# A change to a kernel

A Trainium2 kernel in raw Bass. Each change is traced through the code before it is run; then its result is given, and at the end why.

## The inputs

From the reference program:

~~~python
kernel_name = 'mk_decoder_postln_d1_seqx_r8_d3d1ed'
~~~

The reference program's inputs, by name, type and shape:

~~~text
x: float32 [64, 64, 256]
ctx_2048: float32 [64, 64, 256]
L0_attn_qkv_w: float32 [768, 256]
L0_attn_qkv_b: float32 [768]
L0_attn_out_w: float32 [256, 256]
L0_attn_out_b: float32 [256]
L0_attn_alibi_slopes: float32 [16]
L0_xattn_Wh: float32 [2, 128, 128]
L0_xattn_wg_w: float32 [256, 256]
L0_xattn_wo_w: float32 [256, 256]
L0_xattn_gn_gamma: float32 [256]
L0_xattn_gn_beta: float32 [256]
L0_ffn_gate_w: float32 [64, 256]
L0_ffn_experts_w1: float32 [64, 176, 256]
L0_ffn_experts_w2: float32 [64, 256, 176]
L0_ffn_shared_gate_up: float32 [704, 256]
L0_ffn_shared_down: float32 [256, 352]
~~~

## The kernel

This version passes the check below. Parts that the changes do not touch are left out, as marked.

~~~python
from contextlib import ExitStack
import math
import numpy as np
import concourse.bass as bass
from concourse import mybir
F32 = mybir.dt.float32
BF16 = mybir.dt.bfloat16
I32 = mybir.dt.int32
U32 = mybir.dt.uint32
ACT = mybir.ActivationFunctionType
ALU = mybir.AluOpType
AX = mybir.AxisListType.X
P = 128
B, S, D = 64, 64, 256
T = B * S
NT = T // P
# ... lines 17 to 19 left out
E, I, K = 64, 176, 6
# ... lines 21 to 33 left out
ORD = NT + 1
# ... lines 35 to 37 left out
PER_TILE = {"pt_ready": 2, "pt_evac": 2, "w1_copied": 4, "w2_copied": 4, "h_ready": 2, "gu_ready": 2, "uplace_done": 2, "page_steps": len(PAGE)}
IM = 128
IR = I - IM
IQ = 64
W1 = 2 * (IM + IQ)
UW = W1 + 2 * D
QUAD_CREDIT = {"ux_evac": 4, "silu_done": 5, "y_evac": 6}
CREDIT = 6
def decoder_layer(nc, a, out):
    listd = nc.dram_tensor("expert_rows", ((BLOCKS + 1) * P, ROW), F32, kind="Internal").ap()
    yd = nc.dram_tensor("expert_results", (T * K, D), F32, kind="Internal").ap()
    with ExitStack() as ctx:
        def sb(name, shape, dt=F32):
            return ctx.enter_context(nc.sbuf_tensor(name, shape, dt))
        sems = {}
        def sem(name):
            if name not in sems:
                sems[name] = ctx.enter_context(nc.semaphore(name))
            return sems[name]
        def ev(name, t):
            n = PER_TILE.get(name, 1)
            return sem(name), (t + 1 + CREDIT) * n
        def paged(step, t):
            return sem("page_steps"), (t + CREDIT) * len(PAGE) + PAGE.index(step) + 1
        def clipped(name, t):
            return ev(name, min(t, NT - 1) if isinstance(t, int) else t)
        def half(name, t, h):
            return sem(name), (t + CREDIT) * 2 + h + 1
        def credit(eng, *names):
            for name in names:
                eng.sem_inc(sem(name), QUAD_CREDIT.get(name, CREDIT) * PER_TILE.get(name, 1))
        def drain(lags, ways, since, until=None):
            deep = -(-max(l for l, _ in lags) // ways) * ways
            for s in range(NT + since, NT + (deep if until is None else until)):
                for l, f in lags:
                    if 0 <= s - l < NT:
                        f((s - l) // ways, (s - l) % ways)
        def tiles(eng, lags, ways=2, until=None):
            deep = -(-max(l for l, _ in lags) // ways) * ways
            for s in range(deep):
                for l, f in lags:
                    if s - l >= 0:
                        f((s - l) // ways, (s - l) % ways)
            with eng.Fori(0, (NT - deep) // ways) as i:
                for r in range(ways):
# ... lines 83 to 88 stand in the diff
            return sem(name), q + 1 + QUAD_CREDIT[name]
        def quads(eng, lags, looked_up=(), table=None, per=1, top=1 << 12):
            deep = 4
            looped = eng.value_load(looped_n[0:1, 0:1], min_val=T * K // P // 8 - deep // 2, max_val=BLOCKS // 8 - deep // 2)
            def words_of(q):
                return [eng.value_load(table[0:1, bass.ds(q * per + v, 1)], min_val=0, max_val=top - 1) for v in range(per)]
            def run(k_of, wanted, words=None, then=None):
                for s in range(2):
                    of_lag = {l: words[l][s] for l in words} if words else {}
                    for n, (l, f) in enumerate(lags):
                        if wanted(s - l):
                            k, u = k_of(s - l), (s - l) % 2
                            if f in looked_up:
                                if l not in of_lag:
                                    of_lag[l] = words_of(2 * k + u)
                                f(k, u, *of_lag[l])
                            else:
                                f(k, u)
                        if n == 0 and then is not None:
                            then(s)
            for g in range(deep // 2):
                run(lambda x: (x + 2 * g) // 2, lambda x: x + 2 * g >= 0)
            ahead = {}
            for l in sorted({l for l, f in lags if f in looked_up}):
                ahead[l] = []
                for n in range(2 * per):
                    reg = eng.alloc_register()
                    ahead[l].append(reg)
                    eng.reg_load(reg, table[0:1, (deep - l) * per + n:(deep - l) * per + n + 1])
            with eng.Fori(0, looped) as i:
                if looked_up:
                    words = {l: [[eng.snap(ahead[l][r * per + v], min_val=0, max_val=top - 1) for v in range(per)]
                                 for r in range(2)] for l in ahead}
                    def load_ahead(s):
                        for l in ahead:
                            for n in range(s * per, (s + 1) * per):
                                eng.reg_load(ahead[l][n], table[0:1, bass.ds(i * (2 * per) + (deep - l + 2) * per + n, 1)])
                    run(lambda x: i + (deep + x) // 2, lambda x: True, words, load_ahead)
                else:
                    run(lambda x: i + (deep + x) // 2, lambda x: True)
            for g in range(deep // 2):
                run(lambda x: looped + (deep + x + 2 * g) // 2, lambda x: x + 2 * g < 0)
        consts = {}
        def const(name, src, shape, dt=F32):
            consts[name] = (sb("c_" + name, shape, dt), src)
# ... lines 134 to 160 left out
        places = const("places", a["places"], [P, NT, K])
# ... lines 162 to 172 left out
        xall = sb("xall", [P, NT, D])
        arena = sb("arena", [P, NT * 2 * P + 10816])
# ... lines 175 to 181 left out
        xtall = part([NT, 2, P])
# ... lines 183 to 196 left out
        for name in ("ln1", "gn", "ln2", "ln3"):
# ... lines 198 to 200 left out
        shift = {(name, u): (sb(f"{name}_nm{u}", [P, 1]), sb(f"{name}_sh{u}", [P, 1]))
                 for name in ("ln1", "gn", "ln2", "ln3") for u in range(2)}
        for u in range(2):
            ln["ln3", 2 + u] = ln["gn", u]
            shift["ln3", 2 + u] = shift["gn", u]
# ... lines 206 to 225 left out
        wsum, winv = (sb(n, [P, NT]) for n in ("wsum", "winv"))
        weights = sb("weights", [P, NT, K])
        pair_ve, pair_nm, pair_rs, pair_sh = ([sb(f"pair_{n}{u}", [P, 2]) for u in range(2)] for n in ("ve", "nm", "rs", "sh"))
        fill, after, offset, need, jump, base, place, current = (
            sb(n, [P, E]) for n in ("fill", "after", "offset", "need", "jump", "base", "place", "current"))
        pages = [sb(f"pages{u}", [P, E]) for u in range(2)]
        taken_now, kept_pages = (sb(n, [P, E]) for n in ("taken_now", "kept_pages"))
        hits, hit_pages = (part([NT, NT])[0:E] for i in range(2))
# ... lines 234 to 239 left out
        taken_of, is_taken, count_of, nth = (spare[1][0:E, i * NT:(i + 1) * NT] for i in range(4))
        page_list, starts = (spare[1][0:E, 4 * NT + i * ORD:4 * NT + (i + 1) * ORD] for i in range(2))
        pages_of = spare[1][0:E, 4 * NT + 2 * ORD:4 * NT + 2 * ORD + E]
        cum_t = spare[1][0:E, 4 * NT + 2 * ORD + E:4 * NT + 2 * ORD + E + 1]
# ... lines 244 to 268 left out
        x_used[0] = NT * 2 * P
# ... lines 270 to 295 left out
        ps_taken = psum[0:E, 4, 0:NT]
# ... lines 297 to 319 left out
        def two(stage):
            return lambda k, u: stage(2 * k + u // 2, u % 2)
# ... lines 322 to 333 left out
        def _(sp):
# ... lines 335 to 343 left out
            def fill(k, u):
# ... lines 345 to 347 left out
                if isinstance(k, int) and 2 <= 2 * k + u < 6:
# ... lines 349 to 354 left out
            tiles(sp, [(0, load_a), (0, fill), (6, load_b)])
# ... lines 356 to 359 left out
            sp.wait_ge(*ev("s_ready", NT - 1))
            tiles(sp, [(0, load_c)], ways=4)
            prime(sp, "out_st0", "out_st1", "out_st2", "out_st3")
            sp.wait_ge(*ev("zw_ready", NT - 1))
# ... lines 364 to 405 left out
            tiles(sp, [(0, load_e)], ways=4)
        @block.tensor
        def _(pe):
# ... lines 409 to 413 left out
            def project_v(k, u):
# ... lines 415 to 418 left out
                if isinstance(t, int) and t == 1:
# ... lines 420 to 440 left out
            def prob_transpose(h):
                def stage(k, u):
                    t = 2 * k + u
                    if h == 0:
                        pe.wait_ge(*ev("exp_done", t))
                    pe.wait_ge(*half("pt_evac", t + h - 1, 1 - h))
                    for g in range(4):
                        g2 = 4 * h + g
                        q = pe.transpose(ps_pt[:, g, :], prob[u][:, 2 * g2:2 * g2 + 2, :]
                                         .rearrange("p a s -> p (a s)"), ident[:])
                    q.then_inc(sem("pt_ready"), 1)
                return stage
# ... lines 453 to 460 left out
            def scores(k, u):
# ... lines 462 to 466 left out
                if not isinstance(t, int) or t > 6:
# ... lines 468 to 502 left out
            def b_mix(k, u):
# ... lines 504 to 506 left out
                if isinstance(t, int) and t == 0:
# ... lines 508 to 522 left out
            tiles(pe, [(0, project_v), (0, project_qk), (7, b_scores), (5, b_transpose), (1, prob_transpose(0)), (6, b_mix),
                       (3, out_project), (0, scores), (1, prob_transpose(1)), (2, out_transpose), (1, attend)])
            pe.wait_ge(*ev("ln1_sum", NT - 1))
            pe.wait_ge(sem("late_consts"), n_late)
            pe.wait_ge(*ev("a_kept", NT - 1))
# ... lines 528 to 531 left out
            def c_z_gate(k, u):
                t = 4 * k + u
                pe.wait_ge(*ld("cn_ld", k, u))
                pe.wait_ge(*ev("w_evac", t - 1))
# ... lines 536 to 541 left out
                q.then_inc(sem("zw_ready"), 1)
            def c_out(k, u):
                t = 2 * k + u
                pe.wait_ge(*ev("z_evac", t))
                pe.wait_ge(*ev("gn_done", t - 1))
                for h in range(RH):
                    q = pe.matmul(ps_co[:, h * P:(h + 1) * P], zt[u][:, h, :], wh[:, h, :], start=True, stop=True)
                q.then_inc(sem("co_ready"), 1)
            def c_transpose(k, u):
                t = 2 * k + u
                pe.wait_ge(*ev("gn_done", t))
                pe.wait_ge(*ev("yt_done", t - 1))
                for c in range(2):
                    q = pe.transpose(ps_ct[:, c, :], ln["gn", u][5][:, c * P:(c + 1) * P], ident[:])
                q.then_inc(sem("ct_ready"), 1)
            def c_project(k, u):
                t = 2 * k + u
                pe.wait_ge(*ev("gt_done", t))
                pe.wait_ge(*ev("xsh_done", t - 4))
                for c in range(2):
                    q = pe.matmul(ps_cr, gt[u][:, c, :], wo[:, c, :], start=c == 0, stop=c == 1)
                q.then_inc(sem("cr_ready"), 1)
            def x2_transpose(k, u):
                t = 4 * k + u
                pe.wait_ge(*ev("ln2_done", t))
                pe.wait_ge(*ev("x2t_evac", t - 1))
                for c in range(2):
                    q = pe.transpose(ps_x2t[:, c, :], row[u][:, c * P:(c + 1) * P], ident[:])
                q.then_inc(sem("x2t_ready"), 1)
            def router(k, u):
                t = 2 * k + u
                pe.wait_ge(*ev("x2t_evac", t))
                pe.wait_ge(*ev("rank_read", t - 1))
                for c in range(2):
                    q = pe.matmul(ps_lg, x2t[u][:, c, :], wgate[:, c, :], start=c == 0, stop=c == 1)
                q.then_inc(sem("lg_ready"), 1)
            def ranks(k, u):
                t = 2 * k + u
                pe.wait_ge(*ev("mask_done", t))
                for ps, w in ((ps_before, tri), (ps_total, ones)):
                    q = pe.matmul(ps, w[:], chosen[u][:], start=True, stop=True)
                q.then_inc(sem("rank_ready"), 1)
            def shared_up(g):
                ps = (ps_g, ps_u)[g]
                def stage(k, u):
# ... lines 587 to 592 stand in the diff
                            col = g * SH + SE[m]
                            q = pe.matmul(ps[:, m, :], sgu[:, c, col:col + P], x2t[u][:, c, :],
                                          start=c == 0, stop=c == 1)
                    q.then_inc(sem("gu_ready"), 1)
                return stage
            def shared_down(k, u):
                t = 2 * k + u
                pe.wait_ge(*ev("sh_done", t))
                pe.wait_ge(*ev("xsh_done", t - 1))
                pe.wait_ge(*clipped("ln2_sum", t + 3))
# ... lines 603 to 626 stand in the diff
                q = 2 * k + u
                pe.wait_ge(*quad("silu_done", q))
                pe.wait_ge(*quad("y_evac", q - 1))
                pe.wait_ge(*ev("w2_copied", q))
                for v in range(4):
                    pe.matmul(ps_uy[:, v, :], uhm[:, 4 * u + v, :], uw[:, 4 * u + v, 2 * (IM + IQ) + D:UW],
                              start=True, stop=False)
                for v in range(4):
                    own = slice(v % 2 * IQ, v % 2 * IQ + IR)
                    m = pe.matmul(ps_uy[:, v, :], uhr[own, 2 * u + v // 2, :], uw[own, 4 * u + v, 2 * (IM + IQ):2 * (IM + IQ) + D],
                                  start=False, stop=True)
                m.then_inc(sem("y_ready"), 1)
            def b_up(k, u):
                q = 2 * k + u
                pe.wait_ge(*quad("ux_evac", q))
                pe.wait_ge(*quad("silu_done", q - 1))
                pe.wait_ge(*ev("w1_copied", q))
                for j in range(2):
                    for c in range(2):
                        for h in range(2):
                            v = 2 * j + h
                            m = pe.matmul(ps_hr[h * IQ:(h + 1) * IQ, j * P:(j + 1) * P],
                                          uw[:, 4 * u + v, c * (IM + IQ) + IM:(c + 1) * (IM + IQ)],
                                          uxt[:, 8 * u + 2 * v + c, :], start=c == 0, stop=c == 1)
                m.then_inc(sem("h_ready"), 1)
                for v in range(4):
                    for c in range(2):
                        m = pe.matmul(ps_hm[:, v * P:(v + 1) * P], uw[:, 4 * u + v, c * (IM + IQ):c * (IM + IQ) + IM],
                                      uxt[:, 8 * u + 2 * v + c, :], start=c == 0, stop=c == 1)
                m.then_inc(sem("h_ready"), 1)
            def b_x_t(k, u):
                q = 2 * k + u
                pe.wait_ge(sem(f"ur_ld{u}"), 64 * (k + 1))
                pe.wait_ge(*quad("ux_evac", q - 1))
                for v in range(4):
                    for c in range(2):
                        m = pe.transpose(ps_ux[:, v // 2, (2 * (v % 2) + c) * P:(2 * (v % 2) + c + 1) * P],
                                         ur[:, 4 * u + v, c * P:(c + 1) * P], ident[:])
                m.then_inc(sem("ux_ready"), 1)
            quads(pe, [(1, b_x_t), (4, b_down), (2, b_up)])
        @block.scalar
        def _(act):
            load_consts(act, "qkv_consts", qkv_consts[1:])
            load_consts(act, "bias_consts", bias_consts)
            act.preload_act_table(ACT.Exp)
            credit(act, "v_evac", "ln1_done", "gn_done", "ln2_done", "ln3_done", "q_evac", "exp_done", "pt_evac", "ot_evac", "xbt_evac", "z_evac", "w_evac", "yt_done",
                   "x2t_evac", "lg_evac", "ntop_done", "wexp_done", "tope_done", "th_done",
# ... lines 674 to 678 left out
            def load_xt(k, u):
                t = 2 * k + u
                if not isinstance(t, int) or t >= 2:
# ... lines 682 to 703 left out
            def pt_evac(h):
                def stage(k, u):
                    t = 2 * k + u
                    if h == 0:
                        act.wait_ge(*ev("o_ready", t - 2))
                    act.wait_ge(*half("pt_ready", t, h))
                    act.activation(pt[u][:, 4 * h:4 * h + 4, :], ps_pt, ACT.Copy).then_inc(sem("pt_evac"), 1)
                return stage
            def v_evac(k, u):
# ... lines 713 to 715 left out
                if isinstance(t, int) and t == 1:
# ... lines 717 to 735 left out
            tiles(act, [(2, v_evac), (3, exps), (2, q_evac), (7, xbt_evac), (3, pt_evac(0)), (0, load_xt), (6, apply1),
                        (3, pt_evac(1)), (4, ot_evac)])
            act.wait_ge(sem("late_consts"), n_late)
            def z_evac(k, u):
# ... lines 740 to 742 left out
                act.activation(zt[u][:], ps_z, ACT.Copy).then_inc(sem("z_evac"), 1)
            def w_evac(k, u):
# ... lines 745 to 747 left out
                act.activation(wt[u][:], ps_w, ACT.Relu).then_inc(sem("w_evac"), 1)
            def group_apply(k, u):
                t = 2 * k + u
                act.wait_ge(*ev("ct_ready", t - 2))
                act.wait_ge(*ev("pair_done", t))
                act.activation(ln["gn", u][5][:], ps_co, ACT.Identity, bias=pair_sh[u][:, 0:1],
                               scale=pair_rs[u][:, 0:1]).then_inc(sem("gn_done"), 1)
            def apply2(k, u):
                t = 4 * k + u
                act.wait_ge(*ev("scattered", t - 4))
                act.wait_ge(*ev("xsh_done", t - 4))
                act.activation(row[u][:, D + K:ROW], slot(places, t), ACT.Copy)
                act.wait_ge(*ev("pair_done", t + 2))
                own = u % 2
                act.activation(row[u][:, 0:D], ln["ln2", u % 2][0][:], ACT.Identity, bias=pair_sh[own][:, 1:2],
                               scale=pair_rs[own][:, 1:2]).then_inc(sem("ln2_done"), 1)
            def scale_shift(k, u):
                t = 2 * k + u
                act.wait_ge(*ev("ct_ready", t))
                act.wait_ge(*ev("gt_done", t - 2))
                for c in range(2):
                    q = act.activation(yt[u][:, c, :], ps_ct[:, c, :], ACT.Identity, bias=beta[:, c:c + 1],
                                       scale=gamma[:, c:c + 1])
                q.then_inc(sem("yt_done"), 1)
            def x2t_evac(k, u):
                t = 2 * k + u
                act.wait_ge(*ev("x2t_ready", t))
                act.wait_ge(*ev("gu_ready", t - 2))
                act.activation(x2t[u][:], ps_x2t, ACT.Copy).then_inc(sem("x2t_evac"), 1)
            def lg_evac(k, u):
                t = 2 * k + u
                act.wait_ge(*ev("lg_ready", t))
                act.wait_ge(*ev("rest_done", t - 2))
                act.activation(lg[u][:, 0:E], ps_lg, ACT.Copy).then_inc(sem("lg_evac"), 1)
            def top6_negative(k, u):
                t = 2 * k + u
                act.wait_ge(*ev("top_done", t))
                act.wait_ge(*ev("wexp_done", t - 2))
                act.activation(ntop[u][:], top[u][:, 0:1], ACT.Copy, scale=-1.0).then_inc(sem("ntop_done"), 1)
            def w_exp(k, u):
                t = 2 * k + u
                act.wait_ge(*ev("ntop_done", t))
                act.activation(slot(weights, t), top[u][:, 0:K], ACT.Exp, bias=ntop[u][:],
                               accum_out=wsum[:, bass.ds(t, 1)]).then_inc(sem("wexp_done"), 1)
            def top6_float(k, u):
                t = 4 * k + u
                act.wait_ge(*ev("topi_done", t))
                act.activation(row[u][:, D:D + K], topi[u % 2][:, 0:K], ACT.Copy).then_inc(sem("tope_done"), 1)
            def th_g(k, u):
                t = 2 * k + u
# ... lines 798 to 806 stand in the diff
            def load_rows(k, u, *pages_of_two):
                q = 2 * k + u
                act.wait_ge(*ev("ux_ready", q - 2))
                act.wait_ge(*ev("uplace_done", q - 2))
                settle(act)
                for v in range(4):
                    word = pages_of_two[v // 2]
                    page = word >> 8 if v % 2 else word & 255
                    act.dma_start(ur[:, 4 * u + v, :], listd[bass.ds(page * P, P), :]).then_inc(sem(f"ur_ld{u}"), 16)
            def y_evac(k, u):
                act.wait_ge(*ev("y_ready", 2 * k + u))
                act.wait_ge(sem(f"y_out{u}"), 64 * k + 16)
                act.activation(uy[:, 4 * u:4 * u + 2, :], ps_uy[:, 0:2, :], ACT.Copy)
                act.activation(uy[:, 4 * u + 2:4 * u + 4, :], ps_uy[:, 2:4, :], ACT.Copy).then_inc(sem("y_evac"), 1)
            def silu(k, u):
                q = 2 * k + u
                act.wait_ge(*ev("y_ready", q - 2))
                act.wait_ge(*half("h_ready", q, 0))
                act.activation(uhr[:, 2 * u:2 * u + 2, :], ps_hr.rearrange("p (b n) -> p b n", b=2), ACT.Silu)
                act.wait_ge(*half("h_ready", q, 1))
                act.activation(uhm[:, 4 * u:4 * u + 4, :], ps_hm.rearrange("p (b n) -> p b n", b=4), ACT.Silu)\
                   .then_inc(sem("silu_done"), 1)
            quads(act, [(0, load_rows), (4, y_evac), (2, silu)], (load_rows,), order, 2, 1 << 16)
            def apply3(k, u):
                act.wait_ge(*stored("out_st", k, u))
                norm_apply("ln3", 4 * k + u, u, ln["ln3", u][0][:])
            def store_e(k, u):
                t = 4 * k + u
                act.wait_ge(*ev("ln3_done", t))
                act.dma_start(out[rows(t), :], ln["ln3", u][5][:]).then_inc(sem(f"out_st{u}"), 16)
            tiles(act, [(0, apply3), (0, store_e)], ways=4)
            for u in range(4):
                act.wait_ge(sem(f"out_st{u}"), 16 * (NT // 4 + 1))
        @block.gpsimd
        def _(pool):
            pool.memset(eps[:, 0:1], LN_EPS).then_inc(sem("pool_const"), 1)
            pool.memset(eps[:, 1:2], GN_EPS).then_inc(sem("pool_const"), 1)
            pool.memset(mhalf[:], -0.5).then_inc(sem("pool_const"), 1)
            pool.memset(minus[:], -1.0).then_inc(sem("pool_const"), 1)
            for h in range(2):
                pool.dma_start(junk[0:1, 12 + h:13 + h], a["ident"][0:1, h:h + 1]).then_inc(sem(f"y_out{h}"), 16)
            pool.wait_ge(sem("pool_const"), 4)
            credit(pool, "xnb_done", "ln1_rstd", "ln3_rstd", "scattered", "ln1_var", "ln3_var", "ln1_pow", "ln3_pow",
                   "pair_pow")
            pool.wait_ge(sem("first_consts"), n_first)
            def rstd(name, col, ways=2):
                def stage(k, u):
                    t = ways * k + u
                    _, _, mv, ve, rs, _ = ln[name, u]
                    pool.wait_ge(*ev(name + "_mv", t))
                    pool.tensor_tensor(ve[:], mv[:, 1:2], eps[:, col:col + 1], ALU.add).then_inc(sem(name + "_var"), 1)
                    pool.wait_ge(*ev(name + "_var", t))
                    pool.wait_ge(*ev(name + "_done", t - ways))
                    pool.tensor_tensor(rs[:], ve[:], mhalf[:], ALU.pow)
                    nm, sh_ = shift[name, u]
                    pool.tensor_tensor(nm[:], mv[:, 0:1], minus[:], ALU.mult).then_inc(sem(name + "_pow"), 1)
                    pool.wait_ge(*ev(name + "_pow", t))
                    pool.tensor_tensor(sh_[:], nm[:], rs[:], ALU.mult).then_inc(sem(name + "_rstd"), 1)
                return stage
# ... lines 866 to 870 left out
            tiles(pool, [(0, add_bias), (2, rstd("ln1", 0))])
            pool.wait_ge(sem("filled"), 16 * 2 * NT)
# ... lines 873 to 881 left out
            def scatter(k, u):
                t = 4 * k + u
                if isinstance(t, int) and NT - 4 <= t <= NT - 3:
# ... lines 885 to 895 left out
            tiles(pool, [(1, pair), (5, scatter), (6, scatter_end)], ways=4)
# ... lines 897 to 906 left out
            tiles(pool, [(0, rstd("ln3", 0, 4))], ways=4)
        @block.vector
        def _(dve):
# ... lines 910 to 920 left out
            credit(dve, "k_evac", "s_read", "max_done", "centred", "rinv_done", "o_norm", "ln1_sum",
# ... lines 922 to 924 left out
                   "rank_read", "dest_done", "sg_done", "sh_done", "xsh_done", "xb_kept", "a_kept", "ux_evac", "w1_copied", "w2_copied",
# ... lines 926 to 933 left out
            def norm_stats(name, t, u, src, ways=2):
                norm_sums(name, t, u, src)
                norm_mean(name, t, u, ways)
            def norm_sums(name, t, u, src):
                dve.bn_stats(ln[name, u][1][:], src).then_inc(sem(name + "_stat"), 1)
            def norm_mean(name, t, u, ways=2):
                _, st, mv, _, _, _ = ln[name, u]
                dve.wait_ge(*ev(name + "_stat", t))
                dve.wait_ge(*ev(name + "_done", t - ways))
# ... lines 943 to 999 left out
            def keep_a(k, u):
# ... lines 1001 to 1003 left out
                if isinstance(t, int) and t == 0:
# ... lines 1005 to 1007 left out
            tiles(dve, [(0, k_evac), (7, keep_a), (6, mxt_evac), (0, softmax), (3, residual1), (1, o_inverse), (3, sums1), (1, o_norm),
# ... lines 1009 to 1034 left out
            def pair_in(name, col, ahead):
                def stage(k, u):
                    t = 4 * k + u
                    own = (u + ahead) % 2
                    mv = ln[name, u % 2][2]
                    dve.wait_ge(*ev(name + "_mv", t))
                    dve.wait_ge(*ev("pair_pow", t + ahead - 2))
                    dve.tensor_scalar(pair_ve[own][:, col:col + 1], mv[:, 1:2], (GN_EPS, LN_EPS)[col], None, ALU.add)\
                       .then_inc(sem(name + "_ve"), 1)
                    dve.wait_ge(*ev("pair_done", t + ahead - 2))
                    dve.tensor_scalar(pair_nm[own][:, col:col + 1], mv[:, 0:1], -1.0, None, ALU.mult)\
                       .then_inc(sem(name + "_nm"), 1)
                return stage
# ... lines 1048 to 1052 left out
            def pair_shift(k, u):
                pair_product(4 * k + u, u % 2)
            def group_sums(k, u):
                t = 2 * k + u
                dve.wait_ge(*ev("co_ready", t))
                norm_sums("gn", t, u, ps_co)
            def group_mean(k, u):
                norm_mean("gn", 2 * k + u, u)
            def gated(k, u):
                t = 2 * k + u
                dve.wait_ge(*ev("yt_done", t))
                dve.wait_ge(*ev("w_evac", t))
                dve.wait_ge(*ev("cr_ready", t - 2))
                dve.tensor_tensor(gt[u][:], yt[u][:], wt[u][:], ALU.mult).then_inc(sem("gt_done"), 1)
            def residual2(k, u):
                t = 2 * k + u
                r = ln["ln2", u][0]
# ... lines 1070 to 1072 left out
            def sums2(k, u):
                t = 2 * k + u
                dve.wait_ge(*ev("ln2_sum", t))
                norm_sums("ln2", t, u, ln["ln2", u][0][:])
            def mean2(k, u):
                norm_mean("ln2", 2 * k + u, u)
            def top6(k, u):
                t = 2 * k + u
                dve.wait_ge(*ev("lg_evac", t))
                dve.wait_ge(*ev("wexp_done", t - 2))
                settle(dve)
                dve.max(top[u][:], lg[u][:, 0:E]).then_inc(sem("top_done"), 1)
            def top6_only(k, u):
# ... lines 1086 to 1088 left out
            def top6_index(k, u):
# ... lines 1090 to 1093 left out
            def top6_out(k, u):
# ... lines 1095 to 1098 left out
            def top6_mask(k, u):
# ... lines 1100 to 1103 left out
            def page_offsets(k, u):
# ... lines 1105 to 1109 left out
            def page_need(k, u):
                dve.wait_ge(*ev("rank_read", 2 * k + u))
                dve.tensor_scalar(need[:], after[:], float(P), float(P), ALU.is_gt, ALU.mult).then_inc(sem("page_steps"), 1)
            def page_start(k, u):
# ... lines 1114 to 1116 left out
            def page_filled(k, u):
                dve.tensor_tensor(fill[:], after[:], need[:], ALU.subtract).then_inc(sem("page_steps"), 1)
            def page_beyond(k, u):
                if isinstance(k, int) and NT - 3 <= 2 * k + u <= NT - 2:
                    pair_product(2 * k + u + 3, (u + 1) % 2)
                dve.wait_ge(*paged("start", 2 * k + u))
                dve.scalar_tensor_tensor(jump[:], offset[:], float(CHOSEN + P), pages[u][:], ALU.is_ge, ALU.mult)                   .then_inc(sem("page_steps"), 1)
            def page_taken(k, u):
                t = 2 * k + u
                dve.scalar_tensor_tensor(taken_now[:], after[:], float(P), pages[u][:], ALU.is_gt, ALU.mult)\
                   .then_inc(sem("page_steps"), 1)
            def page_base(k, u):
                t = 2 * k + u
                dve.wait_ge(*paged("beyond", t))
                dve.scalar_tensor_tensor(base[:], current[:], float(P), jump[:], ALU.add, ALU.max).then_inc(sem("page_steps"), 1)
            def page_place(k, u):
                dve.wait_ge(*paged("base", 2 * k + u))
                dve.tensor_tensor(place[:], offset[:], base[:], ALU.add).then_inc(sem("page_steps"), 1)
            def page_moved(k, u):
                t = 2 * k + u
                dve.wait_ge(*paged("taken", t))
                dve.tensor_tensor(current[:], current[:], taken_now[:], ALU.max).then_inc(sem("page_steps"), 1)
            def page_kept(k, u):
                t = 2 * k + u
                dve.wait_ge(*paged("taken", t))
                dve.scalar_tensor_tensor(kept_pages[:], taken_now[:], ident[:, bass.ds(t, 1)], kept_pages[:], ALU.mult, ALU.add)\
                   .then_inc(sem("page_steps"), 1)
            def page_top(k, u):
                dve.wait_ge(*paged("place", 2 * k + u))
                settle(dve)
                dve.max(top_place[:], place[:]).then_inc(sem("page_steps"), 1)
            def destinations(k, u):
                t = 4 * k + u
                dve.wait_ge(*paged("top", t))
                dve.wait_ge(*ev("scattered", t - 4))
                dve.tensor_scalar(dest[u][:], top_place[:, 0:K], float(-CHOSEN - P), None, ALU.add).then_inc(sem("dest_done"), 1)
            def shared_gate(k, u):
                t = 2 * k + u
                dve.wait_ge(*ev("th_done", t))
                dve.wait_ge(*ev("sh_done", t - 2))
                dve.scalar_tensor_tensor(sg[u], th[u], 1.0, ps_g, ALU.add, ALU.mult).then_inc(sem("sg_done"), 1)
            def shared_mul(k, u):
                t = 2 * k + u
                dve.wait_ge(*ev("sg_done", t))
                dve.wait_ge(*ev("gu_ready", t))
                dve.wait_ge(*ev("sd_ready", t - 2))
                dve.scalar_tensor_tensor(sh[u], sg[u], 0.5, ps_u, ALU.mult, ALU.mult).then_inc(sem("sh_done"), 1)
            def add_shared(k, u):
                t = 4 * k + u
# ... lines 1166 to 1180 stand in the diff
                q.then_inc(sem("tab"), 1)
                dve.wait_ge(sem("tab"), steps[0])
            dve.wait_ge(sem("taken_ready"), 1)
            done(dve.tensor_copy(taken_of, ps_taken))
            done(dve.tensor_scalar(is_taken, taken_of, 0.0, None, ALU.is_gt))
            done(dve.tensor_tensor_scan(count_of, ones_f[0:E, 0:NT], is_taken, 0.0, ALU.mult, ALU.add))
            dve.tensor_scalar(pages_of, count_of[:, NT - 1:NT].to_broadcast([E, E]), 1.0, None, ALU.add)\
               .then_inc(sem("pages_done"), 1)
            done(dve.tensor_tensor(nth, count_of, is_taken, ALU.mult))
            dve.wait_ge(sem("pages_done"), 1)
            dve.wait_ge(sem("cum_ready"), 1)
            done(dve.tensor_copy(starts, ps_start[:, 0:ORD]))
            done(dve.tensor_tensor(cum_t, starts[:, 0:1], pages_of[:, 0:1], ALU.add))
            done(dve.tensor_scalar(before_b, iota_b[0:E, :], cum_t, None, ALU.is_ge))
            dve.scalar_tensor_tensor(own_b, iota_b[0:E, :], starts[:, 0:1], before_b, ALU.is_ge, ALU.subtract)\
               .then_inc(sem("own_b_done"), 1)
            done(dve.tensor_tensor(hits, iota_e[0:E, 1:ORD].unsqueeze(2).to_broadcast([E, NT, NT]),
                                   nth.unsqueeze(1).to_broadcast([E, NT, NT]), ALU.is_equal))
            done(dve.tensor_tensor(hit_pages, hits, taken_of.unsqueeze(1).to_broadcast([E, NT, NT]), ALU.mult))
            done(dve.tensor_reduce(page_list[:, 1:ORD], hit_pages, AX, ALU.add))
            dve.tensor_scalar(page_list[:, 1:ORD], page_list[:, 1:ORD], float(-SPARE * P), None, ALU.add)\
               .then_inc(sem("page_list_done"), 1)
            dve.tensor_scalar(page_list[:, 0:1], iota_p[0:E, 0:1], float(P), float(-SPARE * P), ALU.mult, ALU.add)\
               .then_inc(sem("page_list_done"), 1)
            dve.wait_ge(sem("first_ready"), 1)
            done(dve.tensor_tensor(within, iota_b[0:ORD, :], ps_first, ALU.subtract))
            done(dve.tensor_copy(first[:], ps_cum[0:1, :]))
            done(dve.tensor_scalar(quarter[:, 0:1], ps_cum[0:1, E:E + 1], 7.0, None, ALU.add))
            done(dve.tensor_scalar(units_n[:], quarter[:, 0:1], 3, None, ALU.arith_shift_right))
            done(dve.tensor_scalar(looped_n[:], units_n[:], -2.0, None, ALU.add))
            dve.wait_ge(sem("page_ready"), 1)
            dve.scalar_tensor_tensor(found, within, iota_p[0:ORD, 0:1], ps_page, ALU.is_equal, ALU.mult)\
               .then_inc(sem("found_done"), 1)
            done(dve.tensor_scalar(of_block, ps_exp, float(E - 1), None, ALU.min))
            done(dve.memset(packed_f[:], 0.0))
            dve.wait_ge(sem("order_ready"), 1)
            done(dve.tensor_scalar(order_f[:], ps_order[0:1, :], 1.0 / P, float(SPARE), ALU.mult, ALU.add))
            by_two = order_f[:].rearrange("p (g f) -> p f g", f=2)
            done(dve.scalar_tensor_tensor(order[:], by_two[:, 1, :], 256.0, by_two[:, 0, :], ALU.mult, ALU.add))
            dve.sem_inc(sem("tables"), 1)
            of_group = of_block[0:1, :].rearrange("p (g f) -> p f g", f=4)
            for f in (3, 2, 1):
                done(dve.tensor_tensor(steps_f[:], of_group[:, f, :], of_group[:, 0, :], ALU.subtract))
# ... lines 1224 to 1232 stand in the diff
                dve.wait_ge(*half("h_ready", q - 2, 1))
                for b in range(2):
                    m = dve.tensor_copy(uxt[:, 8 * u + 4 * b:8 * u + 4 * b + 4, :],
                                        ps_ux[:, b, :].rearrange("p (c n) -> p c n", c=4))
                m.then_inc(sem("ux_evac"), 1)
            def place_match(k, u):
                q = 2 * k + u
                dve.wait_ge(sem(f"ur_ld{u}"), 64 * (k + 1))
                dve.wait_ge(*half("uplace_done", q - 1, 1))
                dve.tensor_tensor(umatch[:], ur[:, 4 * u:4 * u + 4, D:D + K],
                                  of_block[:, bass.ds(4 * q, 4)].unsqueeze(2).to_broadcast([P, 4, K]), ALU.is_equal)\
                   .then_inc(sem("uplace_done"), 1)
            def place_mul(k, u):
                q = 2 * k + u
                dve.wait_ge(*half("uplace_done", q, 0))
                dve.wait_ge(*ev("uplaces_done", q - 1))
                dve.tensor_tensor(uplace[:], umatch[:], ur[:, 4 * u:4 * u + 4, D + K:ROW], ALU.mult)\
                   .then_inc(sem("uplace_done"), 1)
            kept = [[dve.alloc_register(f"kept{u}{v}") for v in range(4)] for u in range(2)]
            def copy_up(k, u, group):
                experts = [dve.snap(expert_of(group, v), min_val=0, max_val=E - 1) for v in range(4)]
                dve.wait_ge(*half("h_ready", 2 * k + u - 2, 1))
                dve.wait_ge(sem("w1_ld"), 16 * experts[3] + 16)
                for v, e in enumerate(experts):
                    dve.tensor_copy(uw[:, 4 * u + v, 0:W1], ring1[:, bass.ds(e & (WS1 - 1), 1), :].rearrange("p a n -> p (a n)"))\
                       .then_inc(sem("w1_copied"), 1)
                    dve.reg_mov(kept[u][v], e)
            def copy_up_later(k, u, group):
                if not (u == 0 and isinstance(k, int) and k == 0):
                    copy_up(k, u, group)
            copy_up(0, 0, dve.value_load(packed[0:1, 0:1], min_val=0, max_val=(1 << 12) - 1))
            def copy_down(k, u):
                experts = [dve.snap(reg, min_val=0, max_val=E - 1) for reg in kept[u]]
                dve.wait_ge(*ev("y_ready", 2 * k + u - 2))
                dve.wait_ge(sem("w2_ld"), 16 * experts[3] + 16)
                for v, e in enumerate(experts):
                    dve.tensor_copy(uw[:, 4 * u + v, W1:UW], ring2[:, bass.ds(e & (WS2 - 1), 1), :].rearrange("p a n -> p (a n)"))\
                       .then_inc(sem("w2_copied"), 1)
            def place_sum(k, u):
                q = 2 * k + u
                dve.wait_ge(*ev("uplace_done", q))
                dve.wait_ge(*ev("udest_done", q - 2))
                dve.tensor_reduce(uplace_s[u][:], uplace[:], AX, ALU.add).then_inc(sem("uplaces_done"), 1)
            def place_int(k, u):
                dve.wait_ge(*ev("uplaces_done", 2 * k + u))
# ... lines 1278 to 1282 left out
            def add_slot(j):
                def stage(k, u):
                    t = 4 * k + u
                    r = ln["ln3", u][0]
                    if j == 0:
                        dve.wait_ge(*ld("y6_ld", k, u))
                        dve.wait_ge(*ev("ln3_done", t - 4))
                    else:
                        dve.wait_ge(sem(f"e_chain{u % 2}"), (K - 1) * (2 * k + u // 2) + j)
                    dve.scalar_tensor_tensor(r[:], y6[u][:, j, :], weights[:, bass.ds(t, 1), j:j + 1]
                                             .rearrange("p a k -> p (a k)"), r[:] if j else slot(xall, t),
                                             ALU.mult, ALU.add)\
                       .then_inc(sem(f"e_chain{u % 2}" if j < K - 1 else "ln3_sum"), 1)
                return stage
# ... lines 1297 to 1301 left out
            tiles(dve, [(2, sums3), (0, add_slot(0)), (1, add_slot(3)), (2, mean3), (0, add_slot(1)), (1, add_slot(4)),
                        (0, add_slot(2)), (1, add_slot(5))], ways=4)
def _shape_constants():
# ... lines 1305 to 1312 left out
    tok = np.arange(NT)[None, :, None] * P + p[:, None, None]
# ... lines 1314 to 1368 left out
~~~

## The check

Each version is built for the chip and then run in the instruction-level simulator with its race detector on. The run must end, and the outputs must be finite and agree with the reference within bounds. A version can fail by a data race, a semaphore race, a deadlock, NaN or inf, wrong values, a read of memory that it has not written, or a refusal by the build. The simulator fills memory that was never written with NaN and refuses most reads of bytes that still belong to an earlier tile.

## Change 1, to the kernel above

~~~diff
--- before.py
+++ after.py
@@ -83,6 +83,11 @@
                     for l, f in lags:
                         f(i + (deep + r - l) // ways, (r - l) % ways)
             drain(lags, ways, 0, until)
+        def but_last(f):
+            def stage(k, u):
+                if not (isinstance(k, int) and 2 * k + u == NT - 1):
+                    f(k, u)
+            return stage
         def expert_of(group, v):
             return (group & (E - 1)) + ((group >> (4 + 2 * v)) & 3) if v else group & (E - 1)
         def quad(name, q):
@@ -587,6 +592,8 @@
                     t = 2 * k + u
                     if g == 0:
                         pe.wait_ge(*ev("x2t_evac", t))
+                        pe.wait_ge(*ev("sg_done", t - 1))
+                    else:
                         pe.wait_ge(*ev("sh_done", t - 1))
                     for m in range(SC):
                         for c in range(2):
@@ -603,24 +610,25 @@
                 for m in range(SC):
                     q = pe.matmul(ps_sd, sh[u][:, m, :], sdn[:, m, :], start=m == 0, stop=m == SC - 1)
                 q.then_inc(sem("sd_ready"), 1)
-            joined = [(0, c_z_gate), (4, two(ranks)), (0, two(c_out)), (2, two(c_project)), (1, two(c_transpose)), (3, x2_transpose),
-                      (4, two(shared_up(0))), (3, two(router)), (4, two(shared_up(1))),
-                      (5, two(shared_down))]
-            tiles(pe, joined, 4, until=4)
+            tiles(pe, [(0, c_z_gate), (4, two(ranks)), (2, two(c_project)), (3, x2_transpose), (0, two(c_out)),
+                       (1, two(c_transpose)), (3, two(router)), (4, two(but_last(shared_up(0)))), (5, two(shared_down)),
+                       (4, two(but_last(shared_up(1))))], 4, until=4)
             pe.wait_ge(*paged("kept", NT - 1))
             pe.matmul(ps_taken, kept_pages[:], ident[:, 0:NT], start=True, stop=True).then_inc(sem("taken_ready"), 1)
             pe.wait_ge(sem("pages_done"), 1)
             pe.matmul(ps_start, tri_f[0:E, 0:E], pages_of, start=True, stop=True)
             pe.matmul(ps_cum, pages_of, tri_f[0:E, 0:E + 1], start=True, stop=True).then_inc(sem("cum_ready"), 1)
+            shared_up(0)((NT - 1) // 2, (NT - 1) % 2)
             pe.wait_ge(sem("own_b_done"), 1)
             for h in range(2):
                 pe.matmul(ps_exp[h * E:(h + 1) * E, :], ones_f[0:E, :], before_b, start=True, stop=True)
             pe.matmul(ps_first, starts, own_b, start=True, stop=True).then_inc(sem("first_ready"), 1)
+            shared_up(1)((NT - 1) // 2, (NT - 1) % 2)
             pe.wait_ge(sem("page_list_done"), 2)
             pe.matmul(ps_page, page_list, own_b, start=True, stop=True).then_inc(sem("page_ready"), 1)
             pe.wait_ge(sem("found_done"), 1)
             pe.matmul(ps_order, ones_f[0:ORD, :], found, start=True, stop=True).then_inc(sem("order_ready"), 1)
-            drain(joined, 4, 4)
+            shared_down((NT - 1) // 2, (NT - 1) % 2)
             pe.wait_ge(*ev("xsh_done", NT - 1))
             pe.wait_ge(sem("tables"), 1)
             def b_down(k, u):
@@ -798,9 +806,9 @@
                 act.wait_ge(*half("gu_ready", t, 0))
                 act.wait_ge(*ev("sg_done", t - 2))
                 act.activation(th[u], ps_g, ACT.Tanh, scale=0.5).then_inc(sem("th_done"), 1)
-            tiles(act, [(4, two(top6_negative)), (0, two(z_evac)), (4, two(w_exp)), (4, top6_float), (0, two(w_evac)),
-                        (1, two(group_apply)), (3, apply2), (1, two(scale_shift)), (3, two(x2t_evac)), (3, two(lg_evac)),
-                        (4, two(th_g))], ways=4)
+            tiles(act, [(3, apply2), (0, two(z_evac)), (1, two(group_apply)), (4, two(top6_negative)), (3, two(x2t_evac)),
+                        (4, top6_float), (0, two(w_evac)), (1, two(scale_shift)), (3, two(lg_evac)), (4, two(th_g)),
+                        (4, two(w_exp))], ways=4)
             act.preload_act_table(ACT.Silu)
             act.wait_ge(sem("tables"), 1)
             act.wait_ge(*ev("scattered", NT - 1))
@@ -1166,15 +1174,14 @@
                 dve.wait_ge(*ev("sd_ready", t))
                 dve.wait_ge(*ev("ln2_done", t))
                 dve.tensor_tensor(slot(xall, t), ps_sd, row[u][:, 0:D], ALU.add).then_inc(sem("xsh_done"), 1)
-            joined = [(5, two(shared_gate)), (6, add_shared), (5, two(shared_mul)), (4, two(page_offsets)),
-                        (4, two(page_need)), (4, two(page_start)), (4, two(page_filled)), (1, pair_shift),
-                        (4, two(page_beyond)), (4, two(page_taken)), (4, two(page_base)), (4, two(page_place)),
-                        (4, two(page_moved)), (4, two(page_kept)), (4, two(page_top)), (0, two(group_sums)),
-                        (2, two(residual2)), (4, destinations), (0, two(group_mean)), (2, two(sums2)),
-                        (0, pair_in("gn", 0, 0)), (2, two(mean2)), (1, two(gated)), (2, pair_in("ln2", 1, 2)),
-                        (3, two(top6)), (3, two(top6_only)), (3, two(top6_index)), (3, two(top6_out)),
-                        (3, two(top6_mask))]
-            tiles(dve, joined, 4, until=4)
+            tiles(dve, [(1, pair_shift), (6, add_shared), (5, two(shared_gate)), (4, two(page_offsets)),
+                        (4, two(page_need)), (4, two(page_start)), (5, two(shared_mul)), (4, two(page_filled)),
+                        (4, two(page_beyond)), (4, two(page_taken)), (2, two(residual2)), (4, two(page_base)),
+                        (2, two(sums2)), (4, two(page_place)), (2, two(mean2)), (0, two(group_sums)),
+                        (2, pair_in("ln2", 1, 2)), (0, two(group_mean)), (4, two(page_moved)), (4, two(page_kept)),
+                        (4, two(page_top)), (0, pair_in("gn", 0, 0)), (3, two(top6)), (4, destinations),
+                        (3, two(top6_only)), (3, two(top6_index)), (3, two(top6_out)), (1, two(gated)),
+                        (3, two(top6_mask))], 4, until=4)
             steps = [0]
             def done(q):
                 steps[0] += 1
@@ -1224,9 +1231,12 @@
                 done(dve.scalar_tensor_tensor(packed_f[:], packed_f[:], 4.0, steps_f[:], ALU.mult, ALU.add))
             done(dve.scalar_tensor_tensor(packed_f[:], packed_f[:], float(E), of_group[:, 0, :], ALU.mult, ALU.add))
             done(dve.tensor_copy(packed[:], packed_f[:]))
-            drain(joined, 4, 4)
+            add_shared((NT - 2) // 4, (NT - 2) % 4)
+            shared_gate((NT - 1) // 2, (NT - 1) % 2)
+            shared_mul((NT - 1) // 2, (NT - 1) % 2)
             done(dve.reciprocal(winv[:], wsum[:]))
             done(dve.tensor_tensor(weights[:], weights[:], winv[:].unsqueeze(2).to_broadcast([P, NT, K]), ALU.mult))
+            add_shared((NT - 1) // 4, (NT - 1) % 4)
             def ux_evac(k, u):
                 q = 2 * k + u
                 dve.wait_ge(*ev("ux_ready", q))
~~~

### Trace

1. The diff, hunk by hunk.
   - `but_last`: a wrapper that skips a stage when `2*k+u == NT-1` and `k` is an int.
   - `shared_up`: g=0 now waits on `sg_done(t-1)`. The wait on `sh_done(t-1)` moves to g=1. Banks: `ps_g`, `ps_u`.
   - PE list: reordered, with both `shared_up` stages wrapped. `shared_up(0)` for tile 31 goes after `cum_ready`, `shared_up(1)` after `first_ready`. `drain(joined, 4, 4)` becomes one `shared_down`.
   - ACT list: reordered. `w_exp` goes from third place to last, behind `th_g`. It writes `weights` and `wsum`.
   - DVE list: reordered.
   - DVE tail: the drain is written out as `add_shared(30)`, `shared_gate(31)`, `shared_mul(31)`, then the reciprocal and the weights product, then `add_shared(31)`.

2. Trip counts. T = 4096, so NT = 32. `two` gives t = 2*(2k+u//2)+u%2 = 4k+u, so at step s a stage of lag l handles tile s-l. With `until=4` the drain covers s = 32..35. On PE, lag 4 then reaches t = 31 and lag 5 reaches t = 30, so only `shared_down(31)` remains, and the new line issues it with k=15, u=1. `but_last` receives (15, 1) there, 31 == NT-1, and skips. Inside `Fori`, `k` is not an int and nothing is skipped. On DVE, lag 5 reaches 30 and lag 6 reaches 29. What remains is gate(31), mul(31), add(30) and add(31). The calls (7,2), (15,1), (15,1), (7,3) are exactly those. No tile is lost or doubled.

3. Does `ps_g` get overwritten too early? Its readers are `th_g`, on ACT, and `shared_gate`, which waits on `th_done(t)` and increments `sg_done`. `sg_done(t-1)` therefore covers both. `ps_u` is read by `shared_mul`, covered by `sh_done(t-1)` in g=1. Could the two share a bank? Of `gu_ready`, `th_g` waits only on `half("gu_ready", t, 0)`, so the passing kernel already lets ACT read `ps_g` while PE writes `ps_u`; sharing would have collided there. Closed. `gu_ready` still rises g=0 then g=1 for each tile, the last included.

4. `ps_cr` against `ps_sd`. `c_project(t)` waits on `xsh_done(t-4)`, and `shared_down(t)` on `ln2_sum(t+3)`. At step s these are xsh_done(s-6) and ln2_sum(s-2). DVE issues `add_shared(s-6)` second in step s, needing `sd_ready(s-6)` from PE step s-1. `residual2(s-2)` follows in DVE step s, after PE's `c_project(s-2)`, which precedes `shared_down`. In early steps, when no `shared_down` has run, `c_project(1)` waits on `gt_done(1)`. `gated(1)` still comes after `residual2(0)` in DVE step 2, and VectorE's queue is strict FIFO. Closed.

5. Deadlock in a middle step, s = 16. ACT opens with `apply2(13)`, needing `pair_done(15)`, and DVE opens with `pair_shift(15)`, fed by step 15's `pair_in` calls through the pool. PE's `x2_transpose(13)` needs `ln2_done(13)`, just issued. `c_out(16)` needs `z_evac(16)`, second on ACT. `c_transpose(15)` needs `gn_done(15)`, third. `router(13)` needs `x2t_evac(13)` and `rank_read(12)`, which follows PE's `ranks(12)`. `shared_up(0)(12)` needs `sg_done(11)`, third on DVE. DVE's `top6(13)` needs `lg_evac(13)`, which follows `router(13)`. No cycle shows. The wait lines of `z_evac`, `w_evac` and `residual2` are left out.

6. Deadlock at the tail. PE's `shared_up(0)(31)` needs `sg_done(30)` and `shared_up(1)(31)` needs `sh_done(30)`. Both come from DVE step 35, before the table work. PE then goes on to `page_ready` and `order_ready`. DVE's `shared_gate(31)` needs `th_done(31)`, which ACT gives after `gu_ready` half 0. `shared_down(31)` waits on `xsh_done(30)`, from `add_shared(30)`, which needs only `sd_ready(30)`. It ends.

7. Moved stage `w_exp`. It writes `slot(weights, t)` and `accum_out=wsum[:, bass.ds(t, 1)]` and increments `wexp_done`. Early and middle tiles: `top6(t)` and `top6_negative(t)` wait on `wexp_done(t-2)`. At s = 16 `top6(13)` asks for tile 11, done in ACT step 15. The reuse of `top` and `ntop` is covered.

8. Last trip of `w_exp`. Who orders `wsum[:, 31]` and `weights[:, 31, :]` before DVE's tail reads them? The readers are `done(dve.reciprocal(winv[:], wsum[:]))` and `done(dve.tensor_tensor(weights[:], weights[:], winv...))`. `done` increments and waits on `tab` alone, a DVE counter. The last DVE wait on `wexp_done` is in `top6(31)`, for tile 29.

9. The old list had ACT step 35 issue `w_exp(31)` and later `th_g(31)`. ScalarE's queue is strict FIFO by the Trainium skill's PSUM page, so `th_done(31)`, awaited by `shared_gate(31)`, carried `w_exp(31)` with it. Now step 35 is `..., th_g(31), w_exp(31)`. `th_done(31)` covers `w_exp` only up to tile 30.

10. Can another wait between them carry tile 31? `shared_mul(31)` waits on `sg_done(31)`, `gu_ready(31)` and `sd_ready(29)`. `gu_ready(31)` comes from PE, whose waits around it are `sg_done(30)`, `sh_done(30)`, `x2t_evac(31)` and table semaphores from DVE. `x2t_evac(31)` lies in ACT step 34, before `w_exp(31)`. `add_shared(30)` waits on `sd_ready(30)` and `ln2_done(30)`, also earlier than `w_exp(31)`. `add_shared(31)` comes after the reads, and ACT's own wait on `tables` comes after `w_exp`. No path exists.

11. The accesses conflict. ACT writes `wsum` column 31 and DVE reads all 32 columns. ACT writes `weights[:, 31, 0:6]` while DVE reads and rewrites the whole array. Once `th_g(31)` ends, ACT runs `w_exp(31)` while DVE runs gate, mul and reciprocal; the gap is a matter of timing alone.

12. Weighing. Step counts, PSUM reuse and tail progress close. The one loss is the implied order from `w_exp(31)` to the reciprocal through `th_done(31)`, missing on every schedule. Wrong weights for the last tile would need unlucky timing, while the unordered pair is there regardless. The forecast is a data race on `wsum` and `weights`.

Verdict before the run: it fails with a data race (chance of passing: 6 in 100).

### Result

The version failed with a data race.

~~~text
RaceCondition: Single-core race (core 0)
READ(wsum) without proper synchronization with prior op WRITE(wsum) which is Activation instruction #805, but this READ is only synchronized with Activation instructions through #804.
Prior Instruction I-3942 : ACT Activation wait:S[ntop_done]>=38 out=[dt.float32@weights_set+186:[[192, 128], [1, 6]], dt.float32@wsum_set+31:[[32, 128], [1, 1]]] in=[dt.float32@top1_set:[[8, 128], [1, 6]], dt.float32@ntop1_set:[[1, 128], [1, 1]], 1, 0] func=ActivationFunctionType.Exp  update:S[wexp_done]++1
Current Instruction I-7091 : DVE Reciprocal out=[dt.float32@winv_set:[[32, 128], [1, 32]]] in=[dt.float32@wsum_set:[[32, 128], [1, 32]]]  update:S[tab]++1
~~~

## Trying a fix

Step 8 found it, with steps 9 to 11. I-3942 is `w_exp(31)`: `wsum_set+31`, `ntop_done` at (31 + 1 + 6) = 38. I-7091 is the `wsum` reciprocal, ordered through Activation #804 only. The repair must supply a DVE wait on `wexp_done` for tile 31, keeping the new list order.

~~~diff
--- before.py
+++ after.py
@@ -1235,4 +1235,5 @@
             shared_gate((NT - 1) // 2, (NT - 1) % 2)
             shared_mul((NT - 1) // 2, (NT - 1) % 2)
+            dve.wait_ge(*ev("wexp_done", NT - 1))
             done(dve.reciprocal(winv[:], wsum[:]))
             done(dve.tensor_tensor(weights[:], weights[:], winv[:].unsqueeze(2).to_broadcast([P, NT, K]), ALU.mult))
~~~

The wait asks for 38: six credits and 32 increments, one per tile, so no increment is missing or extra. It orders both the `wsum` read and the `weights` rewrite after `w_exp(31)`. ACT needs nothing from the DVE lines behind the wait: `th_g(31)` precedes `shared_gate(31)`, and `ntop_done(31)` is already given. No deadlock arises. A second fault hidden in the reordered lists remains the main risk, and a small one. Chance of passing: 92 in 100.

The patched version passed the check.

The run confirms that one DVE wait on `wexp_done` for tile 31 cures the fault under this check; the patched version was not run on a chip. The writer itself signals that semaphore, so the order is real, and the same wait covers the `weights` product. It gives up only the overlap of `w_exp(31)` with the reciprocal and what follows it on DVE.

## Why change 1 failed

A semaphore on an earlier ACT instruction does not cover a later one; the rule comes from code and message. Before the change `w_exp(31)` stood ahead of `th_g(31)` in one FIFO queue, so the wait of `shared_gate(31)` carried it. The Trainium skill's overview calls unsynchronised concurrent access a real hazard, so the chip is exposed too; a stale read of tile 31's sum would need unlucky timing, and was not run.

The trace in hindsight. The forecast of the trace was right. Steps 8 to 10 decided it. One clause is false: step 6 says `add_shared(30)` "needs only `sd_ready(30)`", but it also waits on `ln2_done(30)`, as step 10 has it. `apply2(30)` gives that in ACT step 33, so the conclusion of step 6 stands. Step 8's "The last DVE wait on `wexp_done` is in `top6(31)`" rested partly on stages whose bodies are left out; the message confirms that none of them ordered the read after the write. Step 5 marked only some of its unseen waits: those of `page_offsets` and of the stages between `top6` and `top6_mask`, for example, are left out too. The patched version keeps every reordered list and adds only the wait, so the deadlock and PSUM doubts of steps 3 to 6 are settled for this check; the simulator settles nothing about the chip. The `weights` half of step 11 was not reported, since the reciprocal comes first.

To carry over. When a stage list on one engine is reordered, look for consumers elsewhere whose order after a given trip of the moved stage comes from a wait on a neighbour's semaphore, even where their engine waits on the stage's own semaphore for earlier trips, and check the last trip, where no later iteration supplies the order.
